# A change to a kernel

A Trainium2 kernel in raw Bass. Each change is traced through the code before it is run; then its result is given, and at the end why.

## The inputs

From the reference program:

~~~python
kernel_name = 'mk_gnn_resnorm_d4_gnn_r8_9f2984'
~~~

The reference program's inputs, by name, type and shape:

~~~text
x: float32 [6250, 64]
src: int32 [200000]
dst: int32 [200000]
edge_attr_16: float32 [200000, 16]
edge_attr_64: float32 [200000, 64]
edge_weight1: float32 [200000, 1]
L0_gnn_u: float32 [1, 64]
L0_gnn_W1: float32 [64, 256]
L0_gnn_b1: float32 [256]
L0_gnn_W2: float32 [256, 64]
L0_gnn_b2: float32 [64]
L1_gnn_u: float32 [16, 1]
L1_gnn_W1: float32 [257, 128]
L1_gnn_b1: float32 [128]
L1_gnn_W2: float32 [128, 64]
L1_gnn_b2: float32 [64]
L1_gnn_gamma: float32 [64]
L1_gnn_beta: float32 [64]
L2_gnn_W1: float32 [128, 64]
L2_gnn_b1: float32 [64]
L2_gnn_W2: float32 [64, 64]
L2_gnn_b2: float32 [64]
L2_gnn_Wg: float32 [64, 64]
L2_gnn_bg: float32 [64]
L3_gnn_W_l: float32 [64, 64]
L3_gnn_b_l: float32 [64]
L3_gnn_W_r: float32 [64, 64]
L3_gnn_b_r: float32 [64]
L3_gnn_W_e: float32 [16, 64]
L3_gnn_att: float32 [4, 16]
L3_gnn_bias: float32 [64]
L3_gnn_gamma: float32 [64]
L3_gnn_beta: float32 [64]
~~~

## The kernel

This version passes the check below. Parts that the changes do not touch are left out, as marked.

~~~python
import itertools
import numpy as np
import concourse.bass as bass
from concourse import mybir
from contextlib import ExitStack
F32 = mybir.dt.float32
I32 = mybir.dt.int32
BF16 = mybir.dt.bfloat16
ALU = mybir.AluOpType
ACT = mybir.ActivationFunctionType
AX = mybir.AxisListType
ds = bass.ds
P = 128
N = 6250
E = 200000
D = 64
H = E // 2
NJ = -(-N // P)
NP = P * NJ
FULLP, LASTJ = N // NJ, N % NJ
W = 512
C = 4
# ... lines 23 to 28 left out
SR, SC = 64, E // 64
KR, KC, KT = 1600, 125, 40
# ... lines 31 to 33 left out
HEADS, HC, ED = 4, 16, 16
# ... lines 35 to 49 left out
    def __init__(self, it, base, unroll=UNROLL):
        self.it, self.base, self.unroll = it, base, unroll
# ... lines 52 to 63 left out
        for lag, step in steps:
# ... lines 65 to 80 left out
def each_group(eng, *steps):
    run_ticks(eng, 0, NG + 1 + max(lag for lag, _ in steps), steps)
def wait_from(eng, sem, value):
    if not isinstance(value, int) or value > 0:
        eng.wait_ge(sem, value)
# ... lines 86 to 90 left out
def both_halves(table, row, width):
    rows = table.rearrange("(h r) f -> r h f", h=2)[ds(row, width), :, :]
    return rows.rearrange("(p c) h f -> p h c f", c=C)
# ... lines 94 to 102 left out
def turn_to_features(nc, bank, by_edges, g, ident, q=P):
    for cc in range(C):
        mm = nc.tensor.transpose(bank[0:q, cc * P:cc * P + g.p], by_edges[0:g.p, cc, :, :].rearrange("p h f -> p (h f)"), ident[0:g.p, 0:g.p])
    return mm
def turn_in_order(nc, bank, by_edges, g, ident):
    for cc in range(C):
        mm = nc.tensor.transpose(by_place(bank, g)[:, :, cc], by_edges[0:g.p, cc, :, :].rearrange("p h f -> p (h f)"), ident[0:g.p, 0:g.p])
    return mm
def turn_to_edges(nc, bank, t, g, ident):
    for cc in range(C):
        mm = nc.tensor.transpose(bank[0:g.p, cc, :], by_place(t, g)[:, :, cc], ident[:, :])
    return mm
def build(nc, x, src, dst, ea16, ea64, ew, w0a, b0a, w0b, b0b, u1, w1a, b1a, w1b, b1b, g1, be1,
          w2a, b2a, w2b, b2b, w2g, b2g, wl, bl, wr, br, we, att, bias3, g3, be3, out):
    ctx = ExitStack()
    with ctx:
        def dram(name, shape, dt):
            return nc.dram_tensor(name, shape, dt, kind="Internal").ap()
        t1 = dram("t1", [E, 2 * D], F32)
        t2 = dram("t2", [E, D], F32)
        t3 = dram("t3", [E, T3], F32)
        start2 = dram("start2", [E, D], F32)
        start3 = dram("start3", [E, D], F32)
        wsum = dram("wsum", [E, 1], F32)
        srcs = dram("srcs", [E, 1], I32)
        dsts = dram("dsts", [E, 1], I32)
# ... lines 129 to 134 stand in the diff
        def ps(c, name, shape, dt=F32):
            return c.enter_context(nc.psum_tensor(f"{name}_{next(serial)}", shape, dt))
        def sem(c, name):
            c.sems.append(nc.alloc_semaphore(f"{name}_{next(serial)}"))
            return c.sems[-1]
        X = sb(ctx, "X", [P, NJ, D])
        ident = sb(ctx, "ident", [P, P])
        nid = sb(ctx, "nid", [P, NJ])
# ... lines 143 to 145 left out
        prime = sb(ctx, "prime", [P, 1])
        ix3, ix4 = (sb(ctx, n, [P, NG + 1, 2, C], I32) for n in ("ix3", "ix4"))
        order = [{k: sb(ctx, f"{k}{o}", [P, NJ], dt) for k, dt in
                  (("first", I32), ("last", I32), ("span", F32), ("cnt", F32))} for o in range(2)]
        with Stage(nc) as c:
            si, di = (sb(c, n, [P, SF], I32) for n in ("si", "di"))
            flip = sb(c, "flip", [P, LOGN - ROW + 1])
            ends = Ends(nc, sb, ps, sem, c, 0, dst, order[0], nid, rowlast)
            ends_1 = Ends(nc, sb, ps, sem, c, 1, srcs, order[1], nid, rowlast, ends)
            blank = Blank(nc, sb, sem, c, start2)
            with Stage(nc) as cc:
                setup(nc, sb, ps, sem, x, src, dst, X, ident, nid, valid, sel2, si, di, flip,
                      Marks(nc, sb, ps, sem, cc, 0, dst, marks, ident, ew, wsum), ends)
# ... lines 159 to 168 stand in the diff
    cut = FULLP // 16 * 16
    for a, b in ((0, cut), (cut, FULLP)):
        yield slice(a, b), NJ, flat[a * NJ:b * NJ, :].rearrange("(p j) f -> p j f", j=NJ)
    yield slice(FULLP, FULLP + 1), LASTJ, flat[FULLP * NJ:N, :].rearrange("(p j) f -> p j f", j=LASTJ)
ROW = LOGN - 7
def network():
    for k in range(1, LOGN + 1):
# ... lines 176 to 192 left out
def setup(nc, sb, ps, sem, x, src, dst, X, ident, nid, valid, sel2, si, di, flip, marks, ends):
    with Stage(nc) as c:
        nodei = sb(c, "nodei", [P, NJ], I32)
        parti = sb(c, "parti", [P, 1], I32)
        bits = sb(c, "bits", [P, LOGN - ROW + 2], I32)
# ... lines 198 to 201 left out
        with nc.Block() as block:
            @block.sync
            def _(sp):
# ... lines 205 to 208 left out
                for t, k in ((si, src), (di, dst)):
                    for part, rows in sort_rows(k):
                        sp.dma_start(t[part, 0:rows.shape[1]], rows).then_inc(pairs_in, 16)
                sp.wait_ge(cleared, 3)
                for s, j, rows in node_rows(x):
                    sp.dma_start(X[s, 0:j, :], rows).then_inc(nodes_in, 16)
# ... lines 215 to 218 left out
            def _(pool):
                nc.gpsimd.memset(zerop[:, :], 0.0).then_inc(made, 1)
                nc.gpsimd.memset(ones2[:, :], 1.0).then_inc(made, 1)
                nc.gpsimd.iota(nodei[:, :], pattern=[[1, NJ]], base=0, channel_multiplier=NJ).then_inc(made, 1)
                nc.gpsimd.iota(parti[:, :], pattern=[[0, 1]], base=0, channel_multiplier=1).then_inc(made, 1)
                pool.wait_ge(made, 4)
                nc.gpsimd.affine_select(out=ident[:, :], in_=zerop[:, :], compare_op=ALU.not_equal, fill=1.0, base=0,
                                        pattern=[[-1, P]], channel_multiplier=1).then_inc(made, 1)
                nc.gpsimd.affine_select(out=sel2g[:, :], in_=ones2[:, :], compare_op=ALU.is_ge, fill=0.0, base=0,
                                        pattern=[[1, P]], channel_multiplier=-D).then_inc(made, 1)
                pool.wait_ge(made, 6)
                nc.gpsimd.affine_select(out=sel2f[:, :], in_=sel2g[:, :], compare_op=ALU.is_ge, fill=0.0, base=D - 1,
                                        pattern=[[-1, P]], channel_multiplier=D).then_inc(made, 1)
            @block.vector
            def _(dve):
# ... lines 234 to 242 left out
                for k in range(ROW, LOGN):
                    at = k - ROW + 1
# ... lines 245 to 259 left out
    cut = full // 16 * 16
# ... lines 261 to 273 left out
def sort_and_edge_sums(nc, sb, ps, sem, si, di, flip, srcs, dsts, ends, ends_1, marks_1, blank, indices, ea64, marks, t1, wsum, wn, ident, sel2):
# ... lines 275 to 280 left out
    with Stage(nc) as c:
# ... lines 282 to 287 left out
        rows = [sb(c, f"rows{i}", [P, 2, C, 2, D]) for i in range(2)]
# ... lines 289 to 294 left out
        stored = [sem(c, f"stored{i}") for i in range(2)]
        turned, spread, feats, summed, maxed, rowed, drained = (
# ... lines 297 to 473 left out
class Marks:
    def __init__(self, nc, sb, ps, sem, c, o, key, marks, ident, ew=None, wsum=None):
        self.nc, self.o, self.flat, self.marks, self.ident, self.ew, self.wsum = nc, o, key.rearrange("e o -> (e o)"), marks, ident, ew, wsum
        self.edge = sb(c, "edge", [SR, SC + 1], I32)
        self.mark = sb(c, "mark", [SR, SC])
# ... lines 479 to 489 left out
    def load(self, sp):
        rows = self.flat.rearrange("(p f) -> p f", f=SC)
        sp.dma_start(self.edge[:, 1:SC + 1], rows).then_inc(self.edges_in, 16)
        with self.nc.allow_non_contiguous_dma(reason="one key of each row"):
# ... lines 494 to 538 left out
class Ends:
    def __init__(self, nc, sb, ps, sem, c, o, key, info, nid, rowlast, lent=None):
        self.nc, self.key, self.info, self.nid, self.rowlast = nc, key, info, nid, rowlast[o]
# ... lines 542 to 549 left out
        self.below1, self.below2, self.below3, self.row, self.upto, self.before = (
            sb(c, n, [P, NJ]) for n in ("below1", "below2", "below3", "row", "upto", "before"))
# ... lines 552 to 559 left out
        with self.nc.allow_non_contiguous_dma(reason="the last key of each block"):
# ... lines 561 to 569 left out
    def fetch_rows(self, pool):
# ... lines 571 to 574 left out
        for j in range(NJ):
            nc.gpsimd.indirect_dma_start(self.rows1[:, j, :], None, self.rowlast, bass.IndirectOffsetOnAxis(ap=self.index1[:, j:j + 1], axis=0),
                                         bounds_check=KT - 1, oob_is_err=False).then_inc(self.rows_in, 16)
    def fetch_keys(self, pool):
        nc = self.nc
        pool.wait_ge(self.v, 7)
        for j in range(NJ):
            nc.gpsimd.indirect_dma_start(self.rows2[:, j, :], None, self.key.rearrange("(r s) o -> r (s o)", s=KC),
                                         bass.IndirectOffsetOnAxis(ap=self.index2[:, j:j + 1], axis=0),
                                         bounds_check=KR - 1, oob_is_err=False).then_inc(self.keys_in, 16)
        pool.wait_ge(self.v, 12)
        with nc.allow_non_contiguous_dma(reason="one count of each partition"):
# ... lines 587 to 589 left out
    def link(self, dve, n, ins):
        ins.then_inc(self.v, 1)
        dve.wait_ge(self.v, n)
# ... lines 593 to 603 left out
        self.link(dve, 6, nc.vector.scalar_tensor_tensor(out=self.row[:, :], in0=self.below1[:, :], scalar=float(KT), in1=self.below2[:, :],
                                                         op0=ALU.mult, op1=ALU.add))
# ... lines 606 to 611 left out
        self.link(dve, 10, nc.vector.scalar_tensor_tensor(out=self.upto[:, :], in0=self.row[:, :], scalar=float(KC), in1=self.below3[:, :],
                                                          op0=ALU.mult, op1=ALU.add))
        self.link(dve, 11, nc.vector.tensor_copy(self.before[:, 1:NJ], self.upto[:, 0:NJ - 1]))
        self.link(dve, 12, nc.vector.memset(self.before[0:1, 0:1], 0.0))
    def finish(self, dve):
        nc, info = self.nc, self.info
# ... lines 618 to 632 left out
UNITS = [(4 * u, min(4, NJ - 4 * u)) for u in range(-(-NJ // 4))]
# ... lines 634 to 639 left out
def column_of(vector):
    return vector.rearrange("(p o) -> p o", o=1)
def norm(nc, sb, sem, ahead, t, o, behind):
    with Stage(nc) as c:
        s_sum, s_mean, s_sq, s_var, s_sd, s_rs = (sb(c, n, [P, NJ]) for n in ("s_sum", "s_mean", "s_sq", "s_var", "s_sd", "s_rs"))
        chain, root = sem(c, "chain"), sem(c, "root")
        with nc.Block() as block:
            @block.vector
            def _(dve):
                count = [0]
                def link(ins):
                    count[0] += 1
                    ins.then_inc(chain, 1)
                    dve.wait_ge(chain, count[0])
                for f in ahead:
                    link(f(nc.vector))
                link(nc.vector.tensor_reduce(s_sum[:, :], t[:, :, :], AX.X, ALU.add))
                link(nc.vector.tensor_scalar(s_mean[:, :], s_sum[:, :], 1.0 / D, None, ALU.mult))
                link(nc.vector.tensor_tensor(o[:, :, :], t[:, :, :], per_node(s_mean), ALU.subtract))
                link(nc.vector.tensor_tensor(t[:, :, :], o[:, :, :], o[:, :, :], ALU.mult))
                link(nc.vector.tensor_reduce(s_sq[:, :], t[:, :, :], AX.X, ALU.add))
                link(nc.vector.tensor_scalar(s_var[:, :], s_sq[:, :], 1.0 / D, EPS, ALU.mult, ALU.add))
                dve.wait_ge(root, 1)
                link(nc.vector.reciprocal(s_rs[:, :], s_sd[:, :]))
                link(nc.vector.tensor_tensor(o[:, :, :], o[:, :, :], per_node(s_rs), ALU.mult))
# ... lines 665 to 667 left out
            def _(act):
                act.wait_ge(chain, len(ahead) + 6)
# ... lines 670 to 680 left out
        for k in range(a, b):
            sp.dma_start(self.flat[:, k * self.width:(k + 1) * self.width], self.zeros[:, :]).then_inc(self.filled, 16)
    def wait(self, eng):
        eng.wait_ge(self.filled, 16 * 100)
def gather_rows(pool, nc, dest, width, table, index, counted):
    for j in range(NJ):
        nc.gpsimd.indirect_dma_start(dest[:, j, :], None, table, bass.IndirectOffsetOnAxis(ap=index[:, j:j + 1], axis=0),
# ... lines 688 to 729 stand in the diff
                if 0 <= t - lag < NU:
# ... lines 731 to 740 stand in the diff
            @block.sync
            def _(sp):
                sp.dma_start(carry[:, :], source[H - 1:H, :].to_broadcast((P, width))).then_inc(small_in, 16)
                sp.dma_start(keyi[:, :], key[H:H + 1, :].to_broadcast((P, 1))).then_inc(small_in, 16)
                if mlp:
                    sp.dma_start(W1[:, :], w0a).then_inc(weights_in, 16)
                    sp.dma_start(W2[:, :, :], w0b.rearrange("(q p) f -> p q f", q=2)).then_inc(weights_in, 16)
                    with nc.allow_non_contiguous_dma(reason="biases by partition"):
                        sp.dma_start(B1[:, :], b0a.rearrange("(q p) -> p q", q=2)).then_inc(weights_in, 16)
# ... lines 750 to 757 stand in the diff
                    sp.dma_start(V2[:, :], w1b).then_inc(weights_in, 16)
                    sp.dma_start(GA[:, :], row_of(g1)).then_inc(weights_in, 16)
                    sp.dma_start(BE[:, :], row_of(be1)).then_inc(weights_in, 16)
                for h, w in enumerate(weights):
                    sp.dma_start(WW[:, h * D:(h + 1) * D], w).then_inc(small_in, 16)
                    if biases:
                        sp.dma_start(BIAS[:, h * D:(h + 1) * D], row_of(biases[h])).then_inc(small_in, 16)
# ... lines 765 to 774 stand in the diff
                        nc.gpsimd.indirect_dma_start(G[:, j, :], None, source, bass.IndirectOffsetOnAxis(ap=info["last"][:, j:j + 1], axis=0),
                                                     bounds_check=E - 1, oob_is_err=False).then_inc(rows_in[u], 16)
                for u, (a, k) in enumerate(UNITS):
                    pool.wait_ge(rowed, u + 1)
# ... lines 779 to 784 stand in the diff
                    n, (a, k) = turn_no[kind, u], UNITS[u]
                    wait_from(pe, copies, n - 1)
                    for j in range(k):
                        mm = nc.tensor.transpose(p_turn[n % 2][0:rows_of, j * P:(j + 1) * P], columns(j), ident[:, :])
                    mm.then_inc(turns, 1)
                def table_rows(u):
                    a, k = UNITS[u]
                    pe.wait_ge(copies, turn_no["z", u] + 1)
                    wait_from(pe, rowed, u)
                    for j in range(k):
                        mm = nc.tensor.matmul(p_tab[:, j, :], fz[u % 2][:, j * P:(j + 1) * P], WW[:, :], start=True, stop=True)
                    mm.then_inc(tabbed, 1)
                def hidden_1(u):
                    n, (a, k) = hid_no["g", u], UNITS[u]
                    pe.wait_ge(copies, turn_no["x", u] + 1)
                    wait_from(pe, acts, n - 1)
                    nc.tensor.matmul(p_hid[n % 2][:, 0:k * P], V1a[:, :], fa[u % 2][:, 0:k * P], start=True, stop=False)
                    nc.tensor.matmul(p_hid[n % 2][:, 0:k * P], V1b[:, :], fx[u % 2][:, 0:k * P], start=False, stop=True).then_inc(hids, 1)
                def hidden_0(u):
                    a, k = UNITS[u]
                    pe.wait_ge(copies, turn_no["0", u] + 1)
                    for q in range(2):
                        n = hid_no[str(q), u]
# ... lines 808 to 829 stand in the diff
                    turn("a", u, lambda j: G[:, a + j, :], P)
                    pe.wait_ge(x1s, u + 1)
                    turn("x", u, lambda j: XM[:, a + j, :], P)
                def turn_0(u):
                    pe.wait_ge(z0s, u + 1)
                    turn("0", u, lambda j: z0[u % 2][:, j, :], D)
                def turn_z(u):
# ... lines 837 to 858 stand in the diff
                    n, (a, k) = turn_no[kind, u], UNITS[u]
                    act.wait_ge(turns, n + 1)
                    nc.scalar.activation(to[0:rows_of, 0:k * P], p_turn[n % 2][0:rows_of, 0:k * P], ACT.Copy).then_inc(copies, 1)
                def to_rows(u):
                    a, k = UNITS[u]
                    act.wait_ge(tabbed, u + 1)
                    nc.scalar.activation(rows[:, a:a + k, :], p_tab[:, 0:k, :], ACT.Copy).then_inc(rowed, 1)
# ... lines 866 to 890 stand in the diff
                    copy("x", u, fx[u % 2], P)
                def copy_0(u):
                    wait_from(act, hids, hid_no["1", u - 2] + 1 if u > 1 else 0)
                    copy("0", u, f0[u % 2], D)
                def copy_z(u):
                    wait_from(act, tabbed, u - 1)
                    copy("z", u, fz[u % 2], D)
                def square_0(u):
                    k = UNITS[u][1]
                    act.wait_ge(ys, u + 1)
                    wait_from(act, v0s, u - 1)
                    nc.scalar.activation(sq0[u % 2][:, 0:k, :], yc[u % 2][:, 0:k, :], ACT.Square, scale=0.125).then_inc(q0s, 1)
                def square_2(u):
                    k = UNITS[u][1]
                    act.wait_ge(zs, u + 1)
                    wait_from(act, v2s, u - 1)
                    nc.scalar.activation(sq2[u % 2][:, 0:k, :], zc[u % 2][:, 0:k, :], ACT.Square, scale=0.125).then_inc(q2s, 1)
                def root_0(u):
                    a, k = UNITS[u]
                    act.wait_ge(v0s, u + 1)
                    nc.scalar.activation(s_sd[:, a:a + k], s_var[:, a:a + k], ACT.Sqrt, bias=eps[:, 0:1]).then_inc(d0s, 1)
                def root_1(u):
                    a, k = UNITS[u]
                    act.wait_ge(v1s, u + 1)
                    nc.scalar.activation(s_sd[:, a:a + k], s_var[:, a:a + k], ACT.Sqrt, bias=eps[:, 0:1]).then_inc(d1s, 1)
                def root_2(u):
                    a, k = UNITS[u]
                    act.wait_ge(v2s, u + 1)
                    nc.scalar.activation(s_sd[:, a:a + k], s_var[:, a:a + k], ACT.Sqrt, bias=eps[:, 0:1]).then_inc(d2s, 1)
                if mlp:
                    act.wait_ge(weights_in, 16 * 14)
# ... lines 922 to 934 stand in the diff
                def link(ins):
                    count[0] += 1
                    ins.then_inc(chain, 1)
                    dve.wait_ge(chain, count[0])
                def mark(ins):
                    count[0] += 1
                    ins.then_inc(chain, 1)
                def mean_of(t, a, k):
                    link(nc.vector.tensor_reduce(s_sum[:, a:a + k], t[:, 0:k, :], AX.X, ALU.add))
                    link(nc.vector.tensor_scalar(s_mean[:, a:a + k], s_sum[:, a:a + k], 1.0 / D, None, ALU.mult))
                def inverse(a, k):
                    link(nc.vector.reciprocal(s_rs[:, a:a + k], s_sd[:, a:a + k]))
                def spread_0(u):
                    a, k = UNITS[u]
                    dve.wait_ge(q0s, u + 1)
                    nc.vector.tensor_reduce(s_var[:, a:a + k], sq0[u % 2][:, 0:k, :], AX.X, ALU.add).then_inc(v0s, 1)
                def spread_1(u):
                    a, k = UNITS[u]
                    dve.wait_ge(q1s, u + 1)
                    nc.vector.tensor_reduce(s_var[:, a:a + k], sq1[u % 2][:, 0:k, :], AX.X, ALU.add).then_inc(v1s, 1)
                def spread_2(u):
                    a, k = UNITS[u]
                    dve.wait_ge(q2s, u + 1)
                    nc.vector.tensor_reduce(s_var[:, a:a + k], sq2[u % 2][:, 0:k, :], AX.X, ALU.add).then_inc(v2s, 1)
                def z_0(u):
# ... lines 960 to 971 stand in the diff
                    a, k = UNITS[u]
                    dve.wait_ge(ys, u + 1)
                    dve.wait_ge(d0s, u + 1)
                    inverse(a, k)
                    nc.vector.tensor_tensor(XM[:, a:a + k, 0:D], yc[u % 2][:, 0:k, :], bn(s_rs[:, a:a + k], k), ALU.mult).then_inc(x1s, 1)
                def combine(u):
                    a, k = UNITS[u]
                    dve.wait_ge(rows_in[u], 16 * k)
                    mark(nc.vector.tensor_tensor(G[:, a:a + k, 0:D], G[:, a:a + k, 0:D], SC[:, a:a + k, :], ALU.add))
                    link(nc.vector.tensor_tensor(G[:, a:a + k, D:2 * D], G[:, a:a + k, D:2 * D], MC[:, a:a + k, :], ALU.max))
                    nc.vector.tensor_tensor(XM[:, a:a + k, D:2 * D], G[:, a:a + k, 0:D], bn(per[:, a:a + k], k), ALU.mult).then_inc(ms, 1)
                def centre_1(u):
                    a, k = UNITS[u]
                    dve.wait_ge(d1s, u + 1)
                    dve.wait_ge(x1s, u + 1)
# ... lines 987 to 994 stand in the diff
                                                        op0=ALU.mult, op1=ALU.add))
                    mean_of(z[u % 2], a, k)
                    nc.vector.tensor_tensor(zc[u % 2][:, 0:k, :], z[u % 2][:, 0:k, :], bn(s_mean[:, a:a + k], k), ALU.subtract).then_inc(zs, 1)
                def pooled(u):
                    a, k = UNITS[u]
                    dve.wait_ge(rows_in[u], 16 * k)
                    wait_from(dve, q2s, u - 1)
                    wait_from(dve, xs, u - 1)
                    link(nc.vector.tensor_tensor(G[:, a:a + k, :], G[:, a:a + k, :], SC[:, a:a + k, :], ALU.add))
                    link(nc.vector.tensor_tensor(G[:, a:a + k, :], G[:, a:a + k, :], bn(per[:, a:a + k], k), ALU.mult))
                    link(nc.vector.tensor_tensor(z[u % 2][:, 0:k, :], G[:, a:a + k, :], X[:, a:a + k, :], ALU.add))
                    mean_of(z[u % 2], a, k)
                    nc.vector.tensor_tensor(zc[u % 2][:, 0:k, :], z[u % 2][:, 0:k, :], bn(s_mean[:, a:a + k], k), ALU.subtract).then_inc(zs, 1)
                def scale_2(u):
                    a, k = UNITS[u]
                    dve.wait_ge(zs, u + 1)
                    dve.wait_ge(d2s, u + 1)
                    inverse(a, k)
                    nc.vector.tensor_tensor(X[:, a:a + k, :], zc[u % 2][:, 0:k, :], bn(s_rs[:, a:a + k], k), ALU.mult).then_inc(xs, 1)
                def biased_rows(u):
                    a, k = UNITS[u]
                    dve.wait_ge(tabbed, u + 1)
                    nc.vector.tensor_tensor(rows[:, a:a + k, :], p_tab[:, 0:k, :], BIAS[:, :].unsqueeze(1).to_broadcast((P, k, 2 * D)), ALU.add).then_inc(rowed, 1)
# ... lines 1018 to 1024 stand in the diff
                    link(nc.vector.tensor_tensor(safe[:, :], iszero[:, :], w, ALU.add))
                    link(nc.vector.reciprocal(inv[:, :], safe[:, :]))
                    link(nc.vector.tensor_tensor(quot[:, :], w, inv[:, :], ALU.mult))
                    link(nc.vector.scalar_tensor_tensor(out=factor[:, :], in0=quot[:, :], scalar=1.0, in1=nz[:, :], op0=ALU.add, op1=ALU.mult))
# ... lines 1029 to 1055 stand in the diff
                        due(t, (FEW + 1, spread_2), (FEW + 5, biased_rows), (FEW + 2, scale_2), (FEW, pooled))
def edges_3(nc, sb, ps, sem, ix, marks, tabg, start, prime, next_start, t2, ident, b2a, w2b, b2b, w2g, b2g):
    MARKS, LAGS, ROUND = 8, 5, 8
    with Stage(nc) as c:
        zeros = sb(c, "zeros", [P, 2, C * D])
        blank, blanked = sem(c, "blank"), sem(c, "blanked")
        W2, WG, W2T, WF = (sb(c, n, [P, P]) for n in ("W2", "WG", "W2T", "WF"))
        B1, B2, BG, BF = (sb(c, n, [P, 1]) for n in ("B1", "B2", "BG", "BF"))
# ... lines 1064 to 1067 left out
        rows = [sb(c, f"rows{i}", [P, 2, C, D]) for i in range(2)]
        p_gate = ps(c, "p_gate", [P, C * P])
        p_first, p_got, p_inter = ([ps(c, f"{n}{i}", [P, C * P]) for i in range(2)] for n in ("p_first", "p_got", "p_inter"))
        p_out = ps(c, "p_out", [P, C, P])
        zeroed, weights_in, folds, folded = (sem(c, n) for n in ("zeroed", "weights_in", "folds", "folded"))
        first_in, got_in = ([sem(c, f"{n}{i}") for i in range(AHEAD)] for n in ("first_in", "got_in"))
        mk_in = [sem(c, f"mk_in{i}") for i in range(MARKS)]
        stored = [sem(c, f"stored{i}") for i in range(2)]
        (turned_first, turned_got, owned, added, relued, mixed, scored, gates, products, summed, rowed, drained) = (
            sem(c, n) for n in ("turned_first", "turned_got", "owned", "added", "relued", "mixed",
                                "scored", "gates", "products", "summed", "rowed", "drained"))
        def each(eng, *steps):
            run_ticks(eng, 0, NG + 1 + max(lag for lag, _ in steps), steps, MARKS + LAGS, ROUND)
        with nc.Block() as block:
            @block.sync
            def _(sp):
                sp.wait_ge(zeroed, 2)
                for h in range(2):
                    at = slice(h * D, (h + 1) * D)
                    for t, w in ((W2, w2b), (WG, w2g)):
                        sp.dma_start(t[at, at], w).then_inc(weights_in, 16)
                    with nc.allow_non_contiguous_dma(reason="biases by partition"):
                        for t, b in ((B1, b2a), (B2, b2b), (BG, b2g)):
                            sp.dma_start(t[at, :], column_of(b)).then_inc(weights_in, 16)
                def load(g):
                    s, m, row = g.slot(AHEAD), g.slot(MARKS), snapped(sp, g.row)
                    wait_from(sp, summed, g.n - MARKS + 1)
                    for h in range(2):
                        at = slice(h * D, (h + 1) * D)
                        sp.dma_start(mk[m][at, 0:g.w], marks[1][h, 0:1, ds(row, g.w)].to_broadcast((D, g.w))).then_inc(mk_in[m], 16)
# ... lines 1098 to 1147 left out
            def _(act):
# ... lines 1149 to 1154 left out
                def to_rows(g):
# ... lines 1156 to 1209 left out
def edges_4(nc, sb, ps, sem, ix, ea16, marks, tabg, start, prime, t3, ident, sel2, we, att):
    R = 2 * HEADS
    with Stage(nc) as c:
# ... lines 1213 to 1225 left out
        rows = [sb(c, f"rows{i}", [P, 2, C, T3]) for i in range(2)]
# ... lines 1227 to 1229 left out
        zeroed, made, weights_in = (sem(c, n) for n in ("zeroed", "made", "weights_in"))
        first_in, got_in, mk_in = ([sem(c, f"{n}{i}") for i in range(AHEAD)] for n in ("first_in", "got_in", "mk_in"))
        stored = [sem(c, f"stored{i}") for i in range(2)]
# ... lines 1233 to 1237 left out
        with nc.Block() as block:
# ... lines 1239 to 1256 left out
            def _(pool):
# ... lines 1258 to 1260 left out
                nc.gpsimd.affine_select(out=second[:, :], in_=onesr[:, :], compare_op=ALU.is_equal, fill=0.0, base=-1,
                                        pattern=[[-HC, R]], channel_multiplier=1).then_inc(made, 1)
# ... lines 1263 to 1435 left out
        rows = sb(c, "rows", [P, NJ, T3])
# ... lines 1437 to 1445 left out
        cleared, rows_in, small_in, chain, fed, exped, totals, rooted = (
            sem(c, n) for n in ("cleared", "rows_in", "small_in", "chain", "fed", "exped", "totals", "rooted"))
# ... lines 1448 to 1460 left out
                def link(ins):
                    count[0] += 1
                    ins.then_inc(chain, 1)
                    dve.wait_ge(chain, count[0])
# ... lines 1465 to 1563 left out
~~~

## The check

Each version is built for the chip and then run in the instruction-level simulator with its race detector on. The run must end, and the outputs must be finite and agree with the reference within bounds. A version can fail by a data race, a semaphore race, a deadlock, NaN or inf, wrong values, a read of memory that it has not written, or a refusal by the build. The simulator fills memory that was never written with NaN and refuses most reads of bytes that still belong to an earlier tile.

## Change 1, to the kernel above

~~~diff
--- before.py
+++ after.py
@@ -129,6 +129,7 @@
         rowlast = [dram(f"rowlast{o}", [KT, KT], I32) for o in range(2)]
         marks = dram("marks", [2, 2, 2, H], BF16)
         tabg = [dram(f"tabg{i}", [NP, D], F32) for i in range(2)]
+        tabo = [dram(f"tabo{i}", [NP, D], F32) for i in range(2)]
         serial = itertools.count()
         def sb(c, name, shape, dt=F32):
             return c.enter_context(nc.sbuf_tensor(f"{name}_{next(serial)}", shape, dt))
@@ -159,10 +160,10 @@
             marks_1 = Marks(nc, sb, ps, sem, c, 1, srcs, marks, ident)
             sort_and_edge_sums(nc, sb, ps, sem, si, di, flip, srcs, dsts, ends, ends_1, marks_1, blank, ((dsts, ix3), (src, ix4)),
                                ea64, marks, t1, wsum, wn, ident, sel2)
-        node_chain(nc, sb, ps, sem, X, order[0], order[1], srcs, nid, ident, prime, t1, (w2a[D:2 * D, :], w2a[0:D, :]), None, tabg[0], start2,
+        node_chain(nc, sb, ps, sem, X, order[0], order[1], srcs, nid, ident, prime, t1, (w2a[D:2 * D, :], w2a[0:D, :]), None, tabg[0], tabo[0], start2,
                    (wn, w0a, b0a, w0b, b0b, u1, w1a, b1a, w1b, b1b, g1, be1))
         edges_3(nc, sb, ps, sem, ix3, marks, tabg[0], start2, prime, start3, t2, ident, b2a, w2b, b2b, w2g, b2g)
-        node_chain(nc, sb, ps, sem, X, order[1], order[0], dst, nid, ident, prime, t2, (wl, wr), (bl, br), tabg[1], start3)
+        node_chain(nc, sb, ps, sem, X, order[1], order[0], dst, nid, ident, prime, t2, (wl, wr), (bl, br), tabg[1], tabo[1], start3)
         edges_4(nc, sb, ps, sem, ix4, ea16, marks, tabg[1], start3, prime, t3, ident, sel2, we, att)
         finish_4(nc, sb, ps, sem, X, order[0], t3, valid, bias3, g3, be3, out)
 def node_rows(flat):
@@ -688,42 +689,40 @@
                                      bounds_check=E - 1, oob_is_err=False).then_inc(counted, 16)
 def bn(t, k, width=D):
     return t.unsqueeze(2).to_broadcast((P, k, width))
-def node_chain(nc, sb, ps, sem, X, info, info_next, key, nid, ident, prime, source, weights, biases, tabg, start, mlp=None):
+def node_chain(nc, sb, ps, sem, X, info, info_next, key, nid, ident, prime, source, weights, biases, tabg, tabo, start, mlp=None):
     width = 2 * D if mlp else D
-    FEW = 11 if mlp else 0
+    FEW = 14 if mlp else 0
     NU = len(UNITS)
     with Stage(nc) as c:
         G, rows = sb(c, "G", [P, NJ, width]), sb(c, "rows", [P, NJ, 2 * D])
         carry, SC = sb(c, "carry", [P, width]), sb(c, "SC", [P, NJ, D])
         WW, BIAS = sb(c, "WW", [D, 2 * D]), sb(c, "BIAS", [P, 2 * D])
-        keyi, keyf, oh = sb(c, "keyi", [P, 1], I32), sb(c, "keyf", [P, 1]), sb(c, "oh", [P, NJ])
+        keyi, feature, at, place = (sb(c, n, [P, 1], I32) for n in ("keyi", "feature", "at", "place"))
         atleast, per, eps = sb(c, "atleast", [P, NJ]), sb(c, "per", [P, NJ]), sb(c, "eps", [P, 1])
         s_sum, s_mean, s_var, s_sd, s_rs = (sb(c, n, [P, NJ]) for n in ("s_sum", "s_mean", "s_var", "s_sd", "s_rs"))
         z, zc, sq2 = ([sb(c, f"{n}{i}", [P, 4, D]) for i in range(2)] for n in ("z", "zc", "sq2"))
         fz = [sb(c, f"fz{i}", [D, 4 * P]) for i in range(2)]
         p_turn, p_hid = ([ps(c, f"{n}{i}", [P, 4 * P]) for i in range(2)] for n in ("p_turn", "p_hid"))
-        p_o0, p_o1 = ps(c, "p_o0", [P, 4, D]), ps(c, "p_o1", [P, 2, 4, D])
-        p_tab, p_prime = ps(c, "p_tab", [P, 4, 2 * D]), ps(c, "p_prime", [P, 1])
+        p_tab, p_y0, p_y1 = ps(c, "p_tab", [P, 4, 2 * D]), ps(c, "p_y0", [P, 4, D]), [ps(c, f"p_y1{i}", [P, 4, D]) for i in range(2)]
         cleared, small_in, weights_in, chain, ready = (sem(c, n) for n in ("cleared", "small_in", "weights_in", "chain", "ready"))
         rows_in = [sem(c, f"rows_in{u}") for u in range(NU)]
         turns, copies, hids, acts = (sem(c, n) for n in ("turns", "copies", "hids", "acts"))
-        zs, q2s, v2s, d2s, xs, tabbed, rowed, primed, firsts, stored = (
-            sem(c, n) for n in ("zs", "q2s", "v2s", "d2s", "xs", "tabbed", "rowed", "primed", "firsts", "stored"))
+        zs, q2s, v2s, d2s, xs, tabbed, rowed, placed, primed, firsts, stored = (
+            sem(c, n) for n in ("zs", "q2s", "v2s", "d2s", "xs", "tabbed", "rowed", "placed", "primed", "firsts", "stored"))
         if mlp:
             wn, w0a, b0a, w0b, b0b, u1, w1a, b1a, w1b, b1b, g1, be1 = mlp
             MC, XM = sb(c, "MC", [P, NJ, D]), sb(c, "XM", [P, NJ, 2 * D])
             GA, BE = sb(c, "GA", [P, D]), sb(c, "BE", [P, D])
-            W1, W2, B1, b2row = sb(c, "W1", [D, 2 * P]), sb(c, "W2", [P, 2, D]), sb(c, "B1", [P, 2]), sb(c, "b2row", [1, D])
-            V1a, V1b, V2, c2row = sb(c, "V1a", [P, P]), sb(c, "V1b", [P, P]), sb(c, "V2", [P, D]), sb(c, "c2row", [1, D])
+            W1, W2, B1, B2 = sb(c, "W1", [D, 2 * P]), sb(c, "W2", [P, 2, D]), sb(c, "B1", [P, 2]), sb(c, "B2", [D, 1])
+            V1a, V1b, V2, C2 = sb(c, "V1a", [P, P]), sb(c, "V1b", [P, P]), sb(c, "V2", [P, D]), sb(c, "C2", [D, 1])
             VU, UB, C1, C1B = (sb(c, n, [P, 1]) for n in ("VU", "UB", "C1", "C1B"))
-            V2C, v2m, c2m = sb(c, "V2C", [P, D]), sb(c, "v2m", [P, 2]), sb(c, "c2m", [1, 2])
-            ones1, b2four, c2four = sb(c, "ones1", [1, P]), sb(c, "b2four", [1, 4, D]), sb(c, "c2four", [1, 4, D])
+            V2C, v2m, C2C, even = sb(c, "V2C", [P, D]), sb(c, "v2m", [P, 2]), sb(c, "C2C", [D, 1]), sb(c, "even", [D, D])
             nz, iszero, safe, inv, quot, factor, reset = (sb(c, n, [P, NJ]) for n in ("nz", "iszero", "safe", "inv", "quot", "factor", "reset"))
-            z0, r0, y, yc, sq0, sq1, v = ([sb(c, f"{n}{i}", [P, 4, D]) for i in range(2)] for n in ("z0", "r0", "y", "yc", "sq0", "sq1", "v"))
-            f0 = [sb(c, f"f0{i}", [D, 4 * P]) for i in range(2)]
+            z0, y, yc, sq0, sq1, v = ([sb(c, f"{n}{i}", [P, 4, D]) for i in range(2)] for n in ("z0", "y", "yc", "sq0", "sq1", "v"))
+            f0, r0, r1 = ([sb(c, f"{n}{i}", [D, 4 * P]) for i in range(2)] for n in ("f0", "r0", "r1"))
             h0, h1, fa, fx, hg = ([sb(c, f"{n}{i}", [P, 4 * P]) for i in range(2)] for n in ("h0", "h1", "fa", "fx", "hg"))
-            z0s, o0s, r0s, ys, q0s, v0s, d0s, x1s, ms, o1s, o1_free, q1s, v1s, d1s = (
-                sem(c, n) for n in ("z0s", "o0s", "r0s", "ys", "q0s", "v0s", "d0s", "x1s", "ms", "o1s", "o1_free", "q1s", "v1s", "d1s"))
+            z0s, y0s, y1s, ys, q0s, v0s, d0s, x1s, ms, meant, y0_free, y1_free, q1s, v1s, d1s = (
+                sem(c, n) for n in ("z0s", "y0s", "y1s", "ys", "q0s", "v0s", "d0s", "x1s", "ms", "meant", "y0_free", "y1_free", "q1s", "v1s", "d1s"))
         TICKS = range(NU + FEW + 7)
         def due(t, *steps):
             for lag, step in steps:
@@ -731,10 +730,10 @@
                     step(t - lag)
         turn_no, hid_no = {}, {}
         for t in TICKS:
-            for kind, lag in (("a", 7), ("x", 7), ("0", 1), ("z", FEW + 3)):
+            for kind, lag in (("a", 8), ("x", 8), ("0", 1), ("z", FEW + 3)):
                 if 0 <= t - lag < NU and (mlp or kind == "z"):
                     turn_no[kind, t - lag] = len(turn_no)
-            for kind, lag in (("g", 8), ("0", 2), ("1", 2)):
+            for kind, lag in (("p", 10), ("g", 9), ("o", 3), ("0", 2), ("1", 2)):
                 if 0 <= t - lag < NU and mlp:
                     hid_no[kind, t - lag] = len(hid_no)
         with nc.Block() as block:
@@ -750,8 +749,9 @@
                         sp.dma_start(C1[:, :], column_of(b1a)).then_inc(weights_in, 16)
                         sp.dma_start(VU[:, :], w1a[4 * D:4 * D + 1, :].rearrange("o f -> f o")).then_inc(weights_in, 16)
                     sp.dma_start(UB[:, :], u1[0:1, 0:1].to_broadcast((P, 1))).then_inc(weights_in, 16)
-                    sp.dma_start(b2row[:, :], b0b.rearrange("(o f) -> o f", o=1)).then_inc(weights_in, 16)
-                    sp.dma_start(c2row[:, :], b1b.rearrange("(o f) -> o f", o=1)).then_inc(weights_in, 16)
+                    with nc.allow_non_contiguous_dma(reason="biases by partition"):
+                        sp.dma_start(B2[:, :], column_of(b0b)).then_inc(weights_in, 16)
+                        sp.dma_start(C2[:, :], column_of(b1b)).then_inc(weights_in, 16)
                     sp.dma_start(V1a[:, :], w1a[D:3 * D, :]).then_inc(weights_in, 16)
                     sp.dma_start(V1b[0:D, :], w1a[0:D, :]).then_inc(weights_in, 16)
                     sp.dma_start(V1b[D:P, :], w1a[3 * D:4 * D, :]).then_inc(weights_in, 16)
@@ -765,10 +765,12 @@
                 for u, (a, k) in enumerate(UNITS):
                     sp.wait_ge(rowed, u + 1)
                     sp.dma_start(tabg.rearrange("(p j) f -> p j f", j=NJ)[:, a:a + k, :], rows[:, a:a + k, 0:D]).then_inc(stored, 16)
-                sp.wait_ge(stored, 16 * NU)
+                    sp.dma_start(tabo.rearrange("(p j) f -> p j f", j=NJ)[:, a:a + k, :], rows[:, a:a + k, D:2 * D]).then_inc(stored, 16)
+                sp.wait_ge(primed, 16)
                 sp.wait_ge(firsts, 16 * NJ)
             @block.gpsimd
             def _(pool):
+                nc.gpsimd.iota(feature[:, :], pattern=[[0, 1]], base=0, channel_multiplier=1).then_inc(placed, 1)
                 pool.wait_ge(cleared, 1)
                 for u, (a, k) in enumerate(UNITS):
                     for j in range(a, a + k):
@@ -779,6 +781,10 @@
                     for j in range(a, a + k):
                         nc.gpsimd.indirect_dma_start(start, bass.IndirectOffsetOnAxis(ap=info_next["first"][:, j:j + 1], axis=0), rows[:, j, D:2 * D], None,
                                                      bounds_check=E - 1, oob_is_err=False).then_inc(firsts, 16)
+                pool.wait_ge(placed, 4)
+                pool.wait_ge(stored, 32 * NU)
+                nc.gpsimd.indirect_dma_start(prime[:, :], None, tabo.rearrange("r f -> (r f)").rearrange("(n o) -> n o", o=1),
+                                             bass.IndirectOffsetOnAxis(ap=place[:, 0:1], axis=0), bounds_check=NP * D - 1, oob_is_err=False).then_inc(primed, 16)
             @block.tensor
             def _(pe):
                 def turn(kind, u, columns, rows_of):
@@ -808,22 +814,30 @@
                         wait_from(pe, acts, n - 1)
                         nc.tensor.matmul(p_hid[n % 2][:, 0:k * P], W1[:, q * P:(q + 1) * P], f0[u % 2][:, 0:k * P], start=True, stop=True).then_inc(hids, 1)
                 def out_1(u):
-                    a, k = UNITS[u]
+                    n, (a, k) = hid_no["p", u], UNITS[u]
                     pe.wait_ge(acts, hid_no["g", u] + 1)
-                    wait_from(pe, o1_free, u - 1)
-                    nc.tensor.matmul(p_o1[:, u % 2, 0:k, :], ones1[:, :], c2four[:, 0:k, :], start=True, stop=False)
+                    wait_from(pe, acts, n - 1)
+                    nc.tensor.matmul(p_hid[n % 2][0:D, 0:k * P], V2C[:, :], hg[u % 2][:, 0:k * P], start=True, stop=True).then_inc(hids, 1)
+                def out_0(u):
+                    n, (a, k) = hid_no["o", u], UNITS[u]
+                    pe.wait_ge(acts, hid_no["1", u] + 1)
+                    wait_from(pe, acts, n - 1)
+                    nc.tensor.matmul(p_hid[n % 2][0:D, 0:k * P], W2[:, 0, :], h0[u % 2][:, 0:k * P], start=True, stop=False)
+                    nc.tensor.matmul(p_hid[n % 2][0:D, 0:k * P], W2[:, 1, :], h1[u % 2][:, 0:k * P], start=False, stop=True).then_inc(hids, 1)
+                def nodes_0(u):
+                    a, k = UNITS[u]
+                    pe.wait_ge(acts, hid_no["o", u] + 1)
+                    wait_from(pe, y0_free, u)
                     for j in range(k):
-                        mm = nc.tensor.matmul(p_o1[:, u % 2, j, :], hg[u % 2][:, j * P:(j + 1) * P], V2C[:, :], start=False, stop=j == k - 1)
-                    mm.then_inc(o1s, 1)
-                def out_0(u):
-                    a, k = UNITS[u]
-                    pe.wait_ge(acts, hid_no["1", u] + 1)
-                    wait_from(pe, r0s, u)
-                    nc.tensor.matmul(p_o0[:, 0:k, :], ones1[:, :], b2four[:, 0:k, :], start=True, stop=False)
+                        mm = nc.tensor.transpose(p_y0[:, j, :], r0[u % 2][:, j * P:(j + 1) * P], ident[0:D, 0:D])
+                    mm.then_inc(y0s, 1)
+                def nodes_1(u):
+                    a, k = UNITS[u]
+                    pe.wait_ge(acts, hid_no["p", u] + 1)
+                    wait_from(pe, y1_free, u - 1)
                     for j in range(k):
-                        nc.tensor.matmul(p_o0[:, j, :], h0[u % 2][:, j * P:(j + 1) * P], W2[:, 0, :], start=False, stop=False)
-                        mm = nc.tensor.matmul(p_o0[:, j, :], h1[u % 2][:, j * P:(j + 1) * P], W2[:, 1, :], start=False, stop=j == k - 1)
-                    mm.then_inc(o0s, 1)
+                        mm = nc.tensor.transpose(p_y1[u % 2][:, j, :], r1[u % 2][:, j * P:(j + 1) * P], ident[0:D, 0:D])
+                    mm.then_inc(y1s, 1)
                 def turn_sums(u):
                     a = UNITS[u][0]
                     pe.wait_ge(ms, u + 1)
@@ -837,22 +851,18 @@
                     a = UNITS[u][0]
                     pe.wait_ge(xs, u + 1)
                     turn("z", u, lambda j: X[:, a + j, :], D)
-                def prime_rows(u):
-                    a, k = UNITS[u]
-                    pe.wait_ge(rowed, u + 1)
-                    for j in range(a, a + k):
-                        mm = nc.tensor.matmul(p_prime[:, :], rows[:, j, :], oh[:, j:j + 1], start=j == 0, stop=j == NJ - 1)
-                    mm.then_inc(primed, 1)
                 pe.wait_ge(small_in, 64 + 32 * bool(biases))
-                pe.wait_ge(ready, 3 if mlp else 1)
                 if mlp:
                     pe.wait_ge(weights_in, 16 * 14)
+                    pe.wait_ge(chain, 2)
+                    nc.tensor.matmul(p_y0[0:D, 0, 0:1], even[:, :], C2[:, :], start=True, stop=True).then_inc(meant, 1)
+                    pe.wait_ge(ready, 3)
                 for t in TICKS:
                     if mlp:
-                        due(t, (FEW + 4, table_rows), (8, hidden_1), (2, hidden_0), (9, out_1), (3, out_0), (7, turn_sums), (1, turn_0),
-                            (FEW + 3, turn_z), (FEW + 6, prime_rows))
+                        due(t, (FEW + 4, table_rows), (10, out_1), (9, hidden_1), (3, out_0), (2, hidden_0), (4, nodes_0), (11, nodes_1),
+                            (8, turn_sums), (1, turn_0), (FEW + 3, turn_z))
                     else:
-                        due(t, (FEW + 4, table_rows), (FEW + 3, turn_z), (FEW + 6, prime_rows))
+                        due(t, (FEW + 4, table_rows), (FEW + 3, turn_z))
             @block.scalar
             def _(act):
                 def copy(kind, u, to, rows_of):
@@ -866,25 +876,30 @@
                 def gelu(u):
                     n, (a, k) = hid_no["g", u], UNITS[u]
                     act.wait_ge(hids, n + 1)
-                    wait_from(act, o1s, u - 1)
+                    wait_from(act, hids, hid_no["p", u - 2] + 1 if u > 1 else 0)
                     nc.scalar.activation(hg[u % 2][:, 0:k * P], p_hid[n % 2][:, 0:k * P], ACT.Gelu, bias=C1B[:, 0:1]).then_inc(acts, 1)
                 def relus(u):
                     a, k = UNITS[u]
-                    wait_from(act, o0s, u - 1)
+                    wait_from(act, hids, hid_no["o", u - 2] + 1 if u > 1 else 0)
                     for q, h in enumerate((h0, h1)):
                         n = hid_no[str(q), u]
                         act.wait_ge(hids, n + 1)
                         nc.scalar.activation(h[u % 2][:, 0:k * P], p_hid[n % 2][:, 0:k * P], ACT.Relu, bias=B1[:, q:q + 1]).then_inc(acts, 1)
                 def square_1(u):
                     k = UNITS[u][1]
-                    act.wait_ge(o1s, u + 1)
+                    act.wait_ge(y1s, u + 1)
                     wait_from(act, v1s, u - 1)
-                    nc.scalar.activation(sq1[u % 2][:, 0:k, :], p_o1[:, u % 2, 0:k, :], ACT.Square, scale=0.125).then_inc(q1s, 1)
+                    nc.scalar.activation(sq1[u % 2][:, 0:k, :], p_y1[u % 2][:, 0:k, :], ACT.Square, scale=0.125).then_inc(q1s, 1)
                 def relu_0(u):
-                    k = UNITS[u][1]
-                    act.wait_ge(o0s, u + 1)
-                    wait_from(act, ys, u - 1)
-                    nc.scalar.activation(r0[u % 2][:, 0:k, :], p_o0[:, 0:k, :], ACT.Relu).then_inc(r0s, 1)
+                    n, (a, k) = hid_no["o", u], UNITS[u]
+                    act.wait_ge(hids, n + 1)
+                    wait_from(act, y0s, u - 1)
+                    nc.scalar.activation(r0[u % 2][:, 0:k * P], p_hid[n % 2][0:D, 0:k * P], ACT.Relu, bias=B2[:, 0:1]).then_inc(acts, 1)
+                def bias_1(u):
+                    n, (a, k) = hid_no["p", u], UNITS[u]
+                    act.wait_ge(hids, n + 1)
+                    wait_from(act, y1s, u - 1)
+                    nc.scalar.activation(r1[u % 2][:, 0:k * P], p_hid[n % 2][0:D, 0:k * P], ACT.Identity, bias=C2C[:, 0:1]).then_inc(acts, 1)
                 def copy_sums(u):
                     wait_from(act, hids, hid_no["g", u - 2] + 1 if u > 1 else 0)
                     copy("a", u, fa[u % 2], P)
@@ -922,13 +937,10 @@
                     act.wait_ge(ready, 3)
                 for t in TICKS:
                     if mlp:
-                        due(t, (8, gelu), (2, relus), (3, relu_0), (9, square_1), (7, copy_sums), (1, copy_0), (FEW + 4, to_rows), (FEW + 3, copy_z),
-                            (5, root_0), (10, root_1), (FEW + 1, root_2), (4, square_0), (FEW, square_2))
+                        due(t, (10, bias_1), (9, gelu), (3, relu_0), (2, relus), (11, square_1), (8, copy_sums), (1, copy_0), (FEW + 4, to_rows), (FEW + 3, copy_z),
+                            (6, root_0), (12, root_1), (FEW + 1, root_2), (5, square_0), (FEW, square_2))
                     else:
                         due(t, (FEW + 1, root_2), (FEW + 3, copy_z), (FEW, square_2))
-                act.wait_ge(primed, NU)
-                nc.scalar.activation(prime[:, :], p_prime[:, :], ACT.Copy).then_inc(ready, 1)
-                act.wait_ge(ready, 4 if mlp else 2)
             @block.vector
             def _(dve):
                 count = [0]
@@ -960,12 +972,16 @@
                     a, k = UNITS[u]
                     wait_from(dve, turns, turn_no["0", u - 2] + 1 if u > 1 else 0)
                     nc.vector.tensor_tensor(z0[u % 2][:, 0:k, :], X[:, a:a + k, :], bn(factor[:, a:a + k], k), ALU.mult).then_inc(z0s, 1)
+                def open_0(u):
+                    a, k = UNITS[u]
+                    dve.wait_ge(y0s, u + 1)
+                    wait_from(dve, ys, u - 1)
+                    nc.vector.tensor_tensor(y[u % 2][:, 0:k, :], p_y0[:, 0:k, :], X[:, a:a + k, :], ALU.add).then_inc(y0_free, 1)
                 def centre_0(u):
                     a, k = UNITS[u]
-                    dve.wait_ge(r0s, u + 1)
+                    dve.wait_ge(y0_free, u + 1)
                     wait_from(dve, q0s, u - 1)
                     wait_from(dve, x1s, u - 1)
-                    link(nc.vector.tensor_tensor(y[u % 2][:, 0:k, :], r0[u % 2][:, 0:k, :], X[:, a:a + k, :], ALU.add))
                     mean_of(y[u % 2], a, k)
                     nc.vector.tensor_tensor(yc[u % 2][:, 0:k, :], y[u % 2][:, 0:k, :], bn(s_mean[:, a:a + k], k), ALU.subtract).then_inc(ys, 1)
                 def scale_0(u):
@@ -987,8 +1003,8 @@
                     wait_from(dve, q2s, u - 1)
                     wait_from(dve, xs, u - 1)
                     inverse(a, k)
-                    nc.vector.tensor_tensor(v[0][:, 0:k, :], p_o1[:, u % 2, 0:k, :], bn(s_rs[:, a:a + k], k), ALU.mult).then_inc(o1_free, 1)
-                    dve.wait_ge(o1_free, u + 1)
+                    nc.vector.tensor_tensor(v[0][:, 0:k, :], p_y1[u % 2][:, 0:k, :], bn(s_rs[:, a:a + k], k), ALU.mult).then_inc(y1_free, 1)
+                    dve.wait_ge(y1_free, u + 1)
                     link(nc.vector.tensor_tensor(v[1][:, 0:k, :], v[0][:, 0:k, :], GA[:, :].unsqueeze(1).to_broadcast((P, k, D)), ALU.mult))
                     link(nc.vector.tensor_tensor(v[0][:, 0:k, :], v[1][:, 0:k, :], BE[:, :].unsqueeze(1).to_broadcast((P, k, D)), ALU.add))
                     link(nc.vector.scalar_tensor_tensor(out=z[u % 2][:, 0:k, :], in0=XM[:, a:a + k, 0:D], scalar=2.0, in1=v[0][:, 0:k, :],
@@ -1018,7 +1034,7 @@
                 nc.vector.memset(G[:, :, :], 0.0).then_inc(cleared, 1)
                 link(nc.vector.memset(eps[:, :], EPS))
                 if mlp:
-                    link(nc.vector.memset(ones1[:, :], 1.0))
+                    link(nc.vector.memset(even[:, :], 1.0 / D))
                     w = wn[:, :, 0]
                     mark(nc.vector.tensor_scalar(nz[:, :], w, 0.0, None, ALU.not_equal))
                     link(nc.vector.tensor_scalar(iszero[:, :], w, 0.0, None, ALU.is_equal))
@@ -1029,27 +1045,28 @@
                     z_0(0)
                     z_0(1)
                     dve.wait_ge(weights_in, 16 * 14)
-                    mark(nc.vector.tensor_copy(b2four[:, :, :], b2row[:, :].unsqueeze(1).to_broadcast((1, 4, D))))
-                    mark(nc.vector.tensor_reduce(v2m[:, 0:1], V2[:, :], AX.X, ALU.add))
-                    link(nc.vector.tensor_reduce(c2m[:, 0:1], c2row[:, :], AX.X, ALU.add))
-                    mark(nc.vector.tensor_scalar(v2m[:, 1:2], v2m[:, 0:1], 1.0 / D, None, ALU.mult))
-                    link(nc.vector.tensor_scalar(c2m[:, 1:2], c2m[:, 0:1], 1.0 / D, None, ALU.mult))
+                    link(nc.vector.tensor_reduce(v2m[:, 0:1], V2[:, :], AX.X, ALU.add))
+                    link(nc.vector.tensor_scalar(v2m[:, 1:2], v2m[:, 0:1], 1.0 / D, None, ALU.mult))
                     mark(nc.vector.tensor_scalar(V2C[:, :], V2[:, :], v2m[:, 1:2], None, ALU.subtract))
-                    mark(nc.vector.tensor_scalar(c2four[:, :, :], c2row[:, :].unsqueeze(1).to_broadcast((1, 4, D)), c2m[:, 1:2], None, ALU.subtract))
+                    dve.wait_ge(meant, 1)
+                    nc.vector.tensor_tensor(C2C[:, :], C2[:, :], p_y0[0:D, 0, 0:1], ALU.subtract).then_inc(ready, 1)
                     link(nc.vector.tensor_scalar(reset[:, :], info["span"][:, :], -1.0, -NEG, ALU.add, ALU.mult))
                     nc.vector.scalar_tensor_tensor(out=C1B[:, :], in0=VU[:, :], scalar=UB[:, 0:1], in1=C1[:, :], op0=ALU.mult, op1=ALU.add).then_inc(ready, 1)
                     nc.vector.tensor_copy(s_sum[:, 0:1], reset[:, 0:1]).then_inc(ready, 1)
                 link(nc.vector.tensor_scalar(atleast[:, :], info["cnt"][:, :], 1.0, None, ALU.max))
                 link(nc.vector.reciprocal(per[:, :], atleast[:, :]))
                 dve.wait_ge(small_in, 64 + 32 * bool(biases))
-                link(nc.vector.tensor_copy(keyf[:, :], keyi[:, :]))
-                nc.vector.tensor_scalar(oh[:, :], nid[:, :], keyf[:, 0:1], None, ALU.is_equal).then_inc(ready, 1)
+                dve.wait_ge(placed, 1)
+                nc.vector.tensor_scalar(at[:, :], keyi[:, :], 6, None, ALU.logical_shift_left).then_inc(placed, 1)
+                nc.vector.tensor_scalar(feature[:, :], feature[:, :], D - 1, None, ALU.bitwise_and).then_inc(placed, 1)
+                dve.wait_ge(placed, 3)
+                nc.vector.tensor_tensor(place[:, :], at[:, :], feature[:, :], ALU.bitwise_or).then_inc(placed, 1)
                 link(nc.vector.tensor_tensor(SC[:, :, :], per_node(info["span"]), per_feature(carry[:, 0:D]), ALU.mult))
                 if mlp:
                     link(nc.vector.tensor_tensor(MC[:, :, :], per_node(reset), per_feature(carry[:, D:2 * D]), ALU.add))
                 for t in TICKS:
                     if mlp:
-                        due(t, (5, spread_0), (10, spread_1), (FEW + 1, spread_2), (6, scale_0), (FEW + 2, scale_2), (11, centre_1), (6, combine), (4, centre_0))
+                        due(t, (5, open_0), (6, spread_0), (12, spread_1), (FEW + 1, spread_2), (7, scale_0), (5, centre_0), (FEW + 2, scale_2), (13, centre_1), (7, combine))
                         if t > 1:
                             due(t, (0, z_0))
                     else:
~~~

### Trace

1. The hunks, in order.
 - Adds DRAM `tabo` [NP, D] ×2 and passes it to `node_chain`.
 - `FEW` goes 11→14; `keyf`, `oh` leave; `feature`, `at`, `place` (I32 [P,1]) arrive.
 - PSUM: `p_o0`, `p_o1`, `p_prime` leave; `p_y0` and `p_y1[2]` arrive.
 - Bias rows become columns `B2`, `C2`, with `C2C` and `even`; `r0`, `r1` become feature-major.
 - `turn_no` and `hid_no` lags change, with new kinds "o" and "p".
 - SP: two column loads, a store to `tabo`, tail waits.
 - Pool: `iota`, then a gather into `prime`.
 - PE: `out_0`, `out_1` by features, `nodes_0`, `nodes_1`, the mean matmul; `prime_rows` leaves.
 - ACT: `relu_0`, `bias_1`, waits; the `prime` copy leaves.
 - DVE: `open_0`, constants, `place`.

2. PSUM banks. `p_turn` 2, `p_hid` 2, `p_tab` [P,4,128] fp32 = 2048 B = 1, `p_y0` 1024 B, `p_y1` two of 1024 B. Does this exceed eight banks? At one bank each the total is 2+2+1+1+2 = 8. If 1 KiB tensors pack instead, `p_y0` and `p_y1[0]` could share a bank, or the two `p_y1` could. Before: 2+2+1, `p_o0` 1 KiB, `p_o1` 2 KiB, `p_prime` 4 B. Packing alone is therefore not excluded by legality, but `p_o1[:,0,0:4]` and `p_o0` would share a bank while PE writes one and ACT reads the other. The passing code could not tolerate that under the collision rule, so tensors sit on whole banks: 8 of 8.

3. Bank conflict across steps with whole banks. `p_y0`: PE writes in `nodes_0`(u) after `wait_from(pe, y0_free, u)`, and DVE `open_0` increments `y0_free` after reading. Closed. `p_y1[u%2]`: PE waits `y1_free` ≥ u-1, so unit u-2 was read by `centre_1`. `square_1` (ACT) reads it as well; `centre_1`(u-2) waits `d1s`, which follows `v1s`, which follows `q1s`. ACT and DVE reads of one bank are thus ordered too. The Trainium skill's PSUM page says a bank × quadrant must be guarded between any two engines; these lines do so.

4. Mean matmul. `p_y0[0:D,0,0:1]` is written by PE and read by DVE for `C2C`. PE's first `nodes_0` must follow that read. After the matmul PE waits `ready` ≥ 3; DVE increments `ready` three times: `C2C`, `C1B`, `s_sum` copy. All three needed, so the read is done. PE waits `chain` ≥ 2 for `even`: chain 1 is `eps`, chain 2 is `even`, both linked, unless a pre-existing increment stands between; none does in the printed lines. `even` is symmetric at 1/64; K=64, M=64, N=1 gives the mean of `C2` on each output partition. `C2` comes under `weights_in` 14.

5. Counting `weights_in`: old loads `b2row`, `c2row` were two, replaced by two columns, so 14 is unchanged. DVE waits 14 before use of `V2`; `C2` is covered as well.

6. Does centring by `C2C` and `V2C` hold? `V2C` = V2 minus each row's mean over outputs; stationary `V2C` [128,64] against `hg` [128,512] gives features × nodes. `bias_1` adds `C2C`[64,1] per feature. Same value as before. `W2[:,q,:]` likewise. The transposes take [64,128] to [128,64] with `ident[0:64,0:64]`. Relu before the transpose is elementwise. Values agree.

7. Hid buffers. Order per tick must match `hid_no`: "p"(10), "g"(9), "o"(3), "0"(2), "1"(2). PE order: `out_1`(10), `hidden_1`(9), `out_0`(3), `hidden_0`(2). ACT order: `bias_1`, `gelu`, `relu_0`, `relus`. Consistent, so `hids` and `acts` count n+1 in each. `wait_from(pe, acts, n-1)` frees buffer n-2. But does PE within one tick depend on ACT of the same tick? `out_0`(u) needs `acts` ≥ no("1",u)+1, a previous tick. `out_1`(u) needs "g" from the previous tick. `nodes_0` (4) after `relu_0` (3), and `nodes_1` (11) after `bias_1` (10). Fine.

8. Turn order: kinds a(8), x(8), 0(1), z(FEW+3). PE: `hidden_0` at lag 2, `turn_sums` 8, `turn_0` 1, `turn_z`. ACT: `copy_sums` 8, `copy_0` 1, `copy_z`. PE `table_rows` is lag 18, `turn_z` 17. The ACT order within a tick puts `to_rows` before `copy_z`, and PE `table_rows` first. Matching.

9. Cross-engine cycles at one tick t. PE waits on ACT in `nodes_0`(t-4), `nodes_1`(t-11), all on earlier ACT ticks. `turn_sums`(t-8) waits `ms`, `x1s`: DVE `scale_0` and `combine` at lag 7, earlier tick. DVE `open_0`(t-5) needs `nodes_0`, PE tick t-1. `centre_0` lag 5 follows `open_0` in the list? The list order is `open_0`, `spread_0`(6), `spread_1`(12), `spread_2`, `scale_0`(7), `centre_0`(5). ACT `square_0`(5) needs `ys`; it stands last in ACT's tick. `spread_0`(t-6) needs `q0s` from ACT tick t-1. `root_0`(6) at ACT precedes `square_0`, needs DVE `spread_0` same tick t. `scale_0`(7) needs `root_0` of t-1. `square_1`(11) waits `y1s` of PE `nodes_1` same tick; PE `nodes_1` needs `bias_1` of t-1. `spread_1`(12), `root_1`(12), `centre_1`(13): ascending.

 ACT `copy_sums`(8) same tick as PE `turn_sums`(8), after `square_1`. PE `turn` waits `copies` ≥ n-1: for "x", n-2 is the last turn of the previous tick; "0" waits for "a" copied in the same tick. ACT `square_1` waits for PE `nodes_1`, which stands before `turn_sums`. No cycle.
 ACT `relu_0`(3) and `relus`(2) wait on PE `out_0`, `hidden_0`, placed before. `hidden_0` q=1 waits `acts` ≥ n-1, with n-2 being the "o" of the same tick: ACT `relu_0` comes before `relus`. Good.

10. `y` reuse. `open_0`(u) writes `y[u%2]`, waiting `ys` ≥ u-1, so `centre_0`(u-2) has finished its last read. `open_0`(u) then `centre_0` waits `y0_free` ≥ u+1. `r0[u%2]` waits `y0s` ≥ u-1, and `r1` waits `y1s` ≥ u-1, i.e. u-2 transposed. `h0` reuse waits `hids` for "o" of u-2; `hg` for "p" of u-2. `yc` reuse waits `q0s` and `x1s` ≥ u-1. `X` is read in `open_0` before `scale_2` writes at lag 16; DVE order and the chain through z close it. `XM` unit slices do not recur.

11. `s_mean`, `s_var` slices are per unit. `s_var` is rewritten by `spread_1` after `root_0`(u): `x1s` transitively. Fine.

12. `prime`. Old: one-hot of `nid == key` selected a row of `rows`, 128 features on partitions. `rows[:, j, :]` as stationary gave 128 outputs: features 0..63 from `rows[...,0:D]` and 64..127 from `rows[...,D:2D]`. New: `feature & 63` for all 128 partitions, indexing `tabo`, which stores `rows[..., D:2D]`. So partitions 0..63 now hold the D:2D half, where the old had the 0:D half. Do edges_3 and edges_4 read `prime[0:D]`? Those lines are left out. `prime` is used for the carry at the half boundary: `start` holds `rows[..., D:2D]` scattered at each node's `first`, and key H begins half 1, whose features occupy partitions D..127 in the "(h f)" layout. Only half 1 needs priming, since half 0 begins on a true first edge. The upper partitions match the old values exactly.

13. Index and order. `at = key << 6`, int on a Vector shift: raw bits, exact; OR exact. Maximum 6249·64+63 = 399999 < NP·D = 401408. `tabo` row p·NJ+j matches node id as `nodei` does. `placed`: iota 1, `at` 2, `feature` 3, `place` 4. DVE waits 1 before both; `feature` is overwritten in place after iota. The increments at 2 and 3 come from one engine and the wait at 3 needs both; Pool waits 4. `keyi` is covered by `small_in`.

14. `stored` gets 32 per unit on SP; Pool waits 32·NU, so all have landed. The 128 single-element gathers write `prime`; SP waits `primed` 16 before its end. Is `prime` still read by an earlier stage? Stages end with their blocks. Does Pool's wait on `rowed` precede? SP's stores wait only on `rowed`. No cycle. The first call's `prime` reads by edges_3 finish before the second `node_chain` block.

15. `ready` in the non-mlp call: previously `oh` gave 1 and ACT reached 2. PE's `ready` ≥ 1 wait went with it. ACT's wait on `ready` is printed only as `act.wait_ge(ready, 3)` under `if mlp`. `root_2` needs `eps`: it waits `v2s`, behind DVE's linked memset. PE uses `ident` from an earlier stage. For mlp, `ready` totals 3.

16. SBUF: `f0`-sized `r0`, `r1` are 2 KiB × 4 = 8 KiB against old `r0` 2 KiB; `even` 256 B; `b2four`, `c2four` (1 KiB each), `b2row`, `c2row`, `ones1` leave. Net about +3.5 KiB per partition. G and rows take 2·49·128·4 = 49 KiB, XM 24.5, SC and MC 24.5, X 12.25; units about 18+4+8+20 more, plus fz 4: below 190 KiB even with `ix3`, `ix4` at 32·(NG+1) B each (NG = 195: 12.25 KiB for both). No excess can be formed from the printed lines.

17. Forecast. The riskiest new access is the `tabo` gather into `prime`, closed by `pool.wait_ge(stored, 32 * NU)` and `placed` 4, with its lower half differing from the old one on unprinted readers. PSUM at exactly eight banks is the second. Neither leads to a failure in printed lines; a pass is expected.

Verdict before the run: it passes the check (chance of passing: 73 in 100).

### Result

The version deadlocked.

~~~text
DeadlockException: Deadlock detected!
simulate(): machine quiescent with 24 timeline(s) still parked — deadlock:
  core 0 I-7537: parked on SemWait { wait: SyncWait { sync_type: semaphore, id: 128, ant_name: Some("rowed_227"), wait_mode: sem_ge_imm, wait_value: Some(1), wait_reg: None }, receive_overhead_ns: 0 }
  core 0 I-7730: parked on SemWait { wait: SyncWait { sync_type: semaphore, id: 128, ant_name: Some("rowed_227"), wait_mode: sem_ge_imm, wait_value: Some(1), wait_reg: None }, receive_overhead_ns: 8 }
  core 0 I-8313: parked on SemWait { wait: SyncWait { sync_type: semaphore, id: 144, ant_name: Some("y1_free_298"), wait_mode: sem_ge_imm, wait_value: Some(3), wait_reg: None }, receive_overhead_ns: 29 }
  core 0 I-8899: parked on SemWait { wait: SyncWait { sync_type: semaphore, id: 135, ant_name: Some("y1s_289"), wait_mode: sem_ge_imm, wait_value: Some(5), wait_reg: None }, receive_overhead_ns: 4 }
  core 0 I-9491: parked on SemWait { wait: SyncWait { sync_type: semaphore, id: 126, ant_name: Some("xs_225"), wait_mode: sem_ge_imm, wait_value: Some(1), wait_reg: None }, receive_overhead_ns: 7 }
[cut]
~~~

## Trying a fix

`xs_225` is waited for at 1. That is `wait_from(dve, xs, u - 1)` in `centre_1(2)`, which runs at tick 2 + 13 = 15. The increment comes from `scale_2(0)` at lag `FEW + 2` = 16, so at tick 16, behind the parked wait on the same engine. The other parked lines follow. `nodes_1(4)` needs `y1_free` 3 from `centre_1(2)`, `square_1(4)` needs `y1s` 5 from `nodes_1(4)`, and both waits for `rowed` 1 need the first table rows. Before the change the lags were 11 and 13: both steps fell in tick 13, with `scale_2` first in the list. Change 1 moved `centre_1` by two but `FEW` by three. With the two `z` buffers and the other lags as printed, a repair has to restore a distance of two. Moving `centre_1` to 14 instead would make `nodes_1(u)` at tick u + 11 wait for tick u + 12, so `FEW` must become 13.

~~~diff
--- before.py
+++ after.py
@@ -692,5 +692,5 @@
 def node_chain(nc, sb, ps, sem, X, info, info_next, key, nid, ident, prime, source, weights, biases, tabg, tabo, start, mlp=None):
     width = 2 * D if mlp else D
-    FEW = 14 if mlp else 0
+    FEW = 13 if mlp else 0
     NU = len(UNITS)
     with Stage(nc) as c:
~~~

With `FEW` at 13, `scale_2(u - 2)` and `centre_1(u)` share tick u + 13 and `scale_2` stands first. `square_2`, `spread_2`, `root_2`, `turn_z` and `table_rows` shift together, and `turn_no` is derived from `FEW`. `nodes_1(u)` waits for `centre_1(u - 2)` in its own tick, which needs only earlier ticks of the other engines. The remaining risk is the `tabo` gather into `prime`, never reached so far, whose lower half differs for unprinted readers. Chance of passing: 85 in 100.

The patched version passed the check.

The run confirms the cause: with `FEW = 13` the schedule ends and the check passes; the patched version was not run on a chip. The patch cures the fault and adds no wait. It gives up only one tick of the change's new spacing before `square_2` and the steps behind it. The gather into `prime` is now reached, but no run tested it alone. "`FEW` must become 13" holds only while every other lag, the order in the `due` lists and the two `z` buffers stay as printed.

## Why change 1 failed

The rule comes from the code: an engine's program issues in order, so a wait placed before the only instruction that satisfies it never ends. Before the change, the gap of two between the lags of `scale_2` and `centre_1`, with `scale_2` first in the `due` list, protected the wait.

A chip would be harmed: the Trainium skill's TensorE page calls the VectorE queue strict FIFO, so the wait would hang there too (not run).

The trace in hindsight. Step 9 went wrong. It closed `centre_1` with "`spread_1`(12), `root_1`(12), `centre_1`(13): ascending" and took lags rising along the data flow as enough. It never tested the buffer-reuse waits of `centre_1`. Step 10 even noted "`scale_2` writes at lag 16" without setting it beside `wait_from(dve, xs, u - 1)`, a printed context line. Putting in u = 2 would have shown the fault.

Step 9 also says that `square_0` stands last in ACT's tick; `square_2` follows it. That slip did no harm. Step 17 looked for the risk in the gather and the banks and left the moved lags out, so its forecast was wrong.

Step 14's "No cycle" covers only the stores and the Pool tail. SP and Pool did park, both at their first wait for `rowed`, as a consequence; the Pool tail was not reached.

Step 16's net growth is nearer 3 KiB than 3.5 KiB: 6,144 + 256 bytes added, less about 3.3 KB for removed rows, `ones1`, `oh` and small columns. The different lower half of `prime`, noted in steps 12 and 17, is also in the patched version and did no harm to the check.

Step 2's argument for whole banks is unsound. It says that the passing code could not let PE write a bank while another engine reads it. But sharing a bank does not mean that: on step 2's own layout the old `p_o1`, 2048 bytes, is one whole bank, PE wrote one half and `centre_1` read the other, ordered by waits, and the code passed. The slip did no harm, since the build accepted the new PSUM tensors.

To carry over. When a software-pipelined schedule's lags are moved, put numbers into each buffer-reuse wait too: for a wait on unit u-2 of a later step on the same engine, that step's lag may exceed the waiter's by at most two, and at exactly two it must come earlier in the tick's list.
